# A change to a kernel

A Trainium2 kernel in raw Bass for eight cores. Each change is traced through the code before it is run; then its result is given, and at the end why.

## The inputs

From the reference program:

~~~python
kernel_name = 'mk_lm_tower_d1_tok_ids2048_r4_8c0732'
~~~

The reference program's inputs, by name, type and shape, before any split over the cores:

~~~text
x: int32 [8, 256]
L0_tok_emb: float32 [12500, 75]
L0_tok_W: float32 [75, 512]
L0_tok_b: float32 [512]
L0_attn_Wq: float32 [512, 512]
L0_attn_Wk: float32 [512, 512]
L0_attn_Wv: float32 [512, 512]
L0_attn_Wo: float32 [512, 512]
L0_attn_lambda_q1: float32 [16]
L0_attn_lambda_k1: float32 [16]
L0_attn_lambda_q2: float32 [16]
L0_attn_lambda_k2: float32 [16]
L0_attn_subln_weight: float32 [32]
L0_ffn_w13: float32 [2816, 512]
L0_ffn_w2: float32 [512, 1408]
L0_ffn_norm_w: float32 [1408]
~~~

## The kernel

This version passes the check below.

~~~python
import numpy as np
import concourse.bass as bass
from concourse import mybir
from concourse.alu_op_type import AluOpType as ALU
from contextlib import ExitStack
F32 = mybir.dt.float32
BF16 = mybir.dt.bfloat16
I32 = mybir.dt.int32
ACT = mybir.ActivationFunctionType
AX = mybir.AxisListType
CORES = 8
T, D, E = 256, 512, 75
E1 = E + 1
H, HD = 16, 16
VD = 2 * HD
F = 1408
P = 128
KD = D // P
KF = F // P
TT = T // P
HC = P // VD
NCH = H // HC
UNITS = TT * H
PAIRS = UNITS // 2
HH = H // 2
LAMBDA_INIT = 0.8 - 0.6 * float(np.exp(-0.3 * 12))
EPS = 1e-5
ROOT_D = float(np.sqrt(np.float32(D)))
ROUND = 1.5 * 2.0 ** 23
CHUNKS = [(0, 512), (512, 512), (1024, 384)]
NC = len(CHUNKS)
WARM_UPS = 20
HALF = D // 2
KEEP_UPS = 1
SLOTS = 6
IQ_HALVES = [(0, 6), (6, KF)]
W2_PIECES = [(0, 3), (3, 6), (6, 9), (9, KF)]
RSTD, AMAX, SCALE, INV, RMS, AMAX2, SCALE2, INV2, VAR, MS, MINUS = range(11)
def schedule():
    jobs = [("WU", 0), ("EC", 0), ("ET", 0), ("GW", (0, 0)), ("VT", 0), ("EM", 0), ("EM", 1), ("LN", 0), ("LN", 1), ("GW", (1, 0)), ("VS", 0),
            ("QK", 0), ("S", 0), ("LM", 0), ("QK", 1), ("LM", 1), ("GW", (0, 1)), ("GW", (1, 1))]
    early = {6: [("SQ", (0, 0))], 10: [("SQ", (0, 1))], 11: [("WO", (0, 0)), ("WO", (0, 1))], 14: [("SQ", (1, 0))]}
    middle = {
        6: [("MS", (0, 0))], 8: [("AT", (0, 0))], 10: [("MS", (0, 1))], 11: [("AT", (0, 1))], 12: [("L1", 0)], 13: [("L2", 0)], 14: [("MS", (1, 0))],
        15: [("AT", (1, 0))],
    }
    end = {
        0: [("GW", (2, 0)), ("GW", (2, 1)), ("V", 0), ("V", 1)], 1: [("QK", 2)], 3: [("QK", 3)],
        5: [("US", (0, 0))], 7: [("RB", (0, 0))],
        9: [("US", (0, 1))], 10: [("RB", (0, 1))], 11: [("WO", (0, 2)), ("WO", (0, 3))], 12: [("KU", 4)],
        13: [("KU", 6), ("US", (1, 0)), ("L3", 0)], 14: [("QT", 0), ("RB", (1, 0)), ("U1", (0, 0))], 15: [("U3", (0, 0)), ("G1", (0, 0))],
        16: [("U1", (0, 1))],
    }
    for t in range(PAIRS + 2):
        units = [u for u in (2 * t, 2 * t + 1) if u < UNITS]
        mixed = 1 <= t <= PAIRS
        if t + 1 < PAIRS:
            jobs += [("S", t + 1)]
        jobs += early.get(t, [])
        if units:
            jobs += [("MAX", t)]
        if mixed:
            jobs += [("RS", t - 1), ("RT", t - 1), ("MIX", t - 1)]
        jobs += [("EXP", u) for u in units]
        jobs += middle.get(t, [])
        if mixed:
            jobs += [("DT", t - 1)]
        if t >= 3 and t % 2 == 1:
            jobs += [("AV", t // 2 - 1)]
        jobs += end.get(t, [])
    jobs += [("US", (1, 1)), ("WO", (1, 0)), ("WO", (1, 1)), ("SQ", (1, 1)), ("MS", (1, 1)), ("G1", (0, 1)), ("U3", (0, 1)), ("RB", (1, 1)),
             ("AT", (1, 1)), ("G2", (0, 0)), ("G3", (0, 0)), ("WO", (1, 2)), ("WO", (1, 3)), ("L1", 1), ("U1", (0, 2)),
             ("L2", 1), ("L3", 1), ("GA", (0, 0)), ("G2", (0, 1)), ("G3", (0, 1)), ("G1", (0, 2)), ("U3", (0, 2)), ("QT", 1), ("GA", (0, 1)),
             ("G2", (0, 2)), ("G3", (0, 2)), ("U1", (1, 0)), ("GA", (0, 2)), ("U3", (1, 0)), ("I1", 0), ("I2", (0, 0)), ("I2", (0, 1)), ("G1", (1, 0)),
             ("G2", (1, 0)), ("G3", (1, 0)), ("U1", (1, 1)), ("IT", (0, 0)), ("U3", (1, 1)), ("IT", (0, 1)), ("GA", (1, 0)), ("G1", (1, 1)), ("G2", (1, 1)), ("G3", (1, 1)),
             ("U1", (1, 2)), ("U3", (1, 2)), ("GA", (1, 1)), ("G1", (1, 2)), ("DN", (0, 0)), ("DN", (0, 1)), ("G2", (1, 2)), ("G3", (1, 2)), ("GA", (1, 2)),
             ("I1", 1), ("I2", (1, 0)), ("I2", (1, 1)), ("IT", (1, 0)), ("IT", (1, 1)), ("Y", 0), ("DN", (1, 0)), ("DN", (1, 1)), ("Y", 1)]
    return jobs
SCHEDULE = schedule()
G_ORDER = [n for kind, n in SCHEDULE if kind == "GW"]
PE_KINDS = ("WU", "KU", "ET", "VT", "EM", "GW", "VS", "QK", "V", "S", "DT", "AV", "SQ", "RB", "WO", "QT", "U1", "U3", "IT", "DN")
FIXED_BANKS = {
    ("WU", 0): 0, ("ET", 0): 4, ("VT", 0): 6, ("EM", 0): 7, ("EM", 1): 5, ("VS", 0): 6, ("V", 0): 5, ("V", 1): 6,
    ("GW", (0, 0)): 0, ("GW", (1, 0)): 1, ("GW", (0, 1)): 7, ("GW", (1, 1)): 5, ("GW", (2, 0)): 7, ("GW", (2, 1)): 6,
    ("NORM", (0, 0)): 7, ("NORM", (0, 1)): 7, ("NORM", (1, 0)): 0, ("NORM", (1, 1)): 0,
    ("WO", 0): 7, ("WO", 1): 2, ("QT", 0): 7, ("QT", 1): 0,
    ("U1", (0, 0)): 1, ("U3", (0, 0)): 7, ("U1", (0, 1)): 3, ("U3", (0, 1)): 4, ("U1", (0, 2)): 5, ("U3", (0, 2)): 1,
    ("U1", (1, 0)): 3, ("U3", (1, 0)): 4, ("U1", (1, 1)): 5, ("U3", (1, 1)): 7, ("U1", (1, 2)): 1, ("U3", (1, 2)): 3,
    ("IT", (0, 0)): 0, ("IT", (0, 1)): 2, ("DN", 0): 6, ("IT", (1, 0)): 0, ("IT", (1, 1)): 2, ("DN", 1): 4,
}
BANK_OF_STAGE = {"SQ": "NORM", "MS": "NORM", "RB": "NORM", "AT": "NORM", "G1": "U1", "G2": "U3"}
def banks_of(kind, n):
    if kind in BANK_OF_STAGE:
        return [FIXED_BANKS[BANK_OF_STAGE[kind], n]]
    if kind == "S":
        return [2 * (n % 2), 2 * (n % 2) + 1]
    if kind in ("MAX", "EXP"):
        return [n % 4]
    if kind == "QK":
        return [(2, 3), (4, 6), (6, 7), (6, 7)][n]
    if kind == "DT":
        return [4]
    if kind == "KU":
        return [7]
    if kind == "AV":
        return [5 + n // 2 % 2]
    if kind in ("WO", "DN"):
        return [FIXED_BANKS[kind, n[0]]]
    return [FIXED_BANKS[kind, n]] if (kind, n) in FIXED_BANKS else []
def need(eng, sem, value):
    if value > 0:
        eng.wait_ge(sem, value)
class Steps:
    def __init__(self, eng, sem):
        self.eng, self.sem, self.done = eng, sem, 0
    def __call__(self, ins):
        self.done += 1
        ins.then_inc(self.sem, 1)
        self.eng.wait_ge(self.sem, self.done)
def build(nc, ids, emb, tok_w, tok_b, wq_t, wk_t, wv_t, wo_t, lams, subln, w13_t, w2_t, norm_w, out):
    with ExitStack() as ctx:
        def sb(name, shape, dt=F32):
            return ctx.enter_context(nc.sbuf_tensor(name, shape, dt))
        def sem(name):
            return ctx.enter_context(nc.semaphore(name))
        w13 = sb("w13", [P, KD, 2 * F])
        weights = sb("weights", [P, 3 * KD * D])
        wqkv = weights[:, :].rearrange("p (m k e) -> p m k e", m=3, k=KD)
        w2 = weights[:, D:D + KF * D].rearrange("p (k d) -> p k d", k=KF)
        wo = sb("wo", [P, KD, D])
        emb_w, emb_c, emb_ct = sb("emb_w", [E1, D]), sb("emb_c", [E1, D]), sb("emb_ct", [P, KD, E1])
        g = sb("g", [E1, 3, D])
        vecs, vec_t = sb("vecs", [P, TT, E1]), sb("vec_t", [E1, TT, P])
        vs, vs_t = sb("vs", [P, TT, E1]), sb("vs_t", [E1, TT, P])
        q_all, k_split, k_all = sb("q_all", [P, NCH, T]), sb("k_split", [P, NCH, 2, T]), sb("k_all", [P, T])
        probs, d_t = sb("probs", [P, SLOTS, 2, T]), sb("d_t", [P, 4, 2, TT, P])
        u_sq, a_t = sb("u_sq", [P, D]), sb("a_t", [P, KD, P])
        h, v = sb("h", [P, TT, D]), sb("v", [P, TT, D])
        xn, relu, gated = sb("xn", [P, TT, D]), sb("relu", [P, 2, 512]), sb("gated", [P, TT, F])
        q, q_t = sb("q", [P, D], BF16), sb("q_t", [P, TT, KD, P])
        iq, iq_t = sb("iq", [P, F], BF16), sb("iq_t", [P, TT, KF, P])
        norm_b = sb("norm_b", [P, F])
        ident, ident_b = sb("ident", [P, P]), sb("ident_b", [P, P], BF16)
        half_mask, head_mask = sb("half_mask", [P, 2]), sb("head_mask", [P, HC])
        idx = sb("idx", [P, TT], I32)
        stats, mv = sb("stats", [P, TT, 6]), sb("mv", [P, TT, 2])
        stats_e, mv_e = sb("stats_e", [E1, 6]), sb("mv_e", [E1, 2])
        var_eps, rstd = sb("var_eps", [P, TT]), sb("rstd", [P, TT])
        minus_half = sb("minus_half", [P, HH])
        neg_max, sums = sb("neg_max", [P, UNITS, 2]), sb("sums", [P, UNITS, 2])
        ratio = sb("ratio", [P, UNITS])
        ms, rms = sb("ms", [P, TT, H]), sb("rms", [P, TT, H])
        rms_wide = sb("rms_wide", [P, D // 2])
        col, sum_sq, amax_3 = sb("ffn_col", [P, TT, 11]), sb("sum_sq", [P, TT, NC]), sb("amax_3", [P, TT, NC])
        lam_in, lam_p = sb("lam_in", [P, 4, HD]), sb("lam_p", [P, 2, HD])
        lam_s, lam_e, neg_lam = sb("lam_s", [P, 2]), sb("lam_e", [P, 2]), sb("neg_lam", [P, 1])
        subln_col = sb("subln_col", [P, 1])
        scores = [ctx.enter_context(nc.psum_tensor(f"scores{n}", [P, 1024], F32)) for n in range(2)]
        bank = [scores[n // 2][:, n % 2 * 512:(n % 2 + 1) * 512] for n in range(4)]
        bank += [ctx.enter_context(nc.psum_tensor(f"bank{n}", [P, 512], F32)) for n in range(4, 8)]
        idx_in, gathered, emb_w_in = sem("idx_in"), [sem("gathered0"), sem("gathered1")], sem("emb_w_in")
        w_in = [[sem(f"w_in{m}{half}") for half in range(2)] for m in range(3)]
        wo_in = sem("wo_in")
        lam_in_ok, norm_in = sem("lam_in_ok"), sem("norm_in")
        w13_in, w2_in = [sem(f"w13_in{n}") for n in range(2 * NC)], [sem(f"w2_in{n}") for n in range(len(W2_PIECES))]
        ident_zero, ident_ok, ident_b_ok, ones_ok, half_ok = sem("ident_zero"), sem("ident_ok"), sem("ident_b_ok"), sem("ones_ok"), sem("half_ok")
        masks_ok = sem("masks_ok")
        lam_sums, lam_exp, subln_ok = sem("lam_sums"), sem("lam_exp"), sem("subln_ok")
        emb_c_ok, emb_turned, emb_ct_ok, g_done, g_ok = sem("emb_c_ok"), sem("emb_turned"), sem("emb_ct_ok"), sem("g_done"), sem("g_ok")
        vec_turned, vec_t_ok, emb_done, h_ok = sem("vec_turned"), sem("vec_t_ok"), sem("emb_done"), sem("h_ok")
        var_ok, rstd_ok, vs_ok, vs_turned, vs_t_ok = sem("var_ok"), sem("rstd_ok"), sem("vs_ok"), sem("vs_turned"), sem("vs_t_ok")
        q_done, k_done, q_all_ok, k_split_ok, k_all_ok = sem("q_done"), sem("k_done"), sem("q_all_ok"), sem("k_split_ok"), sem("k_all_ok")
        v_done, v_ok = sem("v_done"), sem("v_ok")
        scored, max_ok, exp_ok, mixed_ok = sem("scored"), sem("max_ok"), sem("exp_ok"), sem("mixed_ok")
        rs_ok, rt_ok = sem("rs_ok"), sem("rt_ok")
        d_turned, d_t_ok, av_done = sem("d_turned"), sem("d_t_ok"), sem("av_done")
        u_sq_ok, ssq_done, ms_ok, rms_ok, rms_turned, rms_wide_ok, a_t_ok, wo_done = (
            sem("u_sq_ok"), sem("ssq_done"), sem("ms_ok"), sem("rms_ok"), sem("rms_turned"), sem("rms_wide_ok"), sem("a_t_ok"), sem("wo_done"))
        mean_ok, centred_ok, scale_ok, rounded_ok = sem("mean_ok"), sem("centred_ok"), sem("scale_ok"), sem("rounded_ok")
        var2_ok, rstd2_ok, biased_ok, q_ok = sem("var2_ok"), sem("rstd2_ok"), sem("biased_ok"), sem("q_ok")
        q_turned, q_t_ok, x1_done, x3_done = sem("q_turned"), sem("q_t_ok"), sem("x1_done"), sem("x3_done")
        relu_ok, relu_sq_ok, gated_ok = sem("relu_ok"), sem("relu_sq_ok"), sem("gated_ok")
        sums_ok, inner_ok, ms2_ok, rms2_ok = sem("sums_ok"), sem("inner_ok"), sem("ms2_ok"), sem("rms2_ok")
        biased2_ok, iq_ok, iq_turned, iq_t_ok = sem("biased2_ok"), sem("iq_ok"), sem("iq_turned"), sem("iq_t_ok")
        down_done, y_ok, y_stored = sem("down_done"), sem("y_ok"), [sem("y_stored0"), sem("y_stored1")]
        dve_step = sem("dve_step")
        def w13_piece(w, n):
            c0, w_ = CHUNKS[n // 2]
            return w[:, :, (n % 2) * F + c0:(n % 2) * F + c0 + w_]
        block = ctx.enter_context(nc.Block())
        @block.sync
        def _(sp):
            sp.dma_start(idx[:, :], ids).then_inc(idx_in, 16)
            sp.dma_start(emb_w[0:E, :], tok_w).then_inc(emb_w_in, 16)
            sp.dma_start(emb_w[E:E1, :], tok_b).then_inc(emb_w_in, 16)
            def load_half(m, src, half):
                cols = slice(half * HALF, (half + 1) * HALF)
                sp.dma_start(wqkv[:, m, :, cols], src.rearrange("(k p) e -> p k e", p=P)[:, :, cols]).then_inc(w_in[m][half], 16)
            load_half(0, wq_t, 0)
            load_half(1, wk_t, 0)
            for i in range(TT):
                sp.wait_ge(gathered[i], 16)
            load_half(0, wq_t, 1)
            load_half(1, wk_t, 1)
            for n, lv in enumerate(lams):
                sp.dma_start(lam_in[:, n, :], lv.partition_broadcast(P)).then_inc(lam_in_ok, 16)
            for half in range(2):
                load_half(2, wv_t, half)
            for r in range(HC):
                sp.dma_start(subln_col[r * VD:(r + 1) * VD, :], subln).then_inc(lam_in_ok, 16)
            sp.dma_start(wo[:, :, :], wo_t.rearrange("(k p) e -> p k e", p=P)).then_inc(wo_in, 16)
            for n in range(2 * NC):
                sp.dma_start(w13_piece(w13, n), w13_piece(w13_t.rearrange("(k p) f -> p k f", p=P), n)).then_inc(w13_in[n], 16)
            sp.dma_start(norm_b[:, :], norm_w.partition_broadcast(P)).then_inc(norm_in, 16)
            sp.wait_ge(g_done, 6)
            for n, (k0, k1) in enumerate(W2_PIECES):
                sp.dma_start(w2[:, k0:k1, :], w2_t.rearrange("(k p) d -> p k d", p=P)[:, k0:k1, :]).then_inc(w2_in[n], 16)
            for i in range(TT):
                sp.wait_ge(y_ok, i + 1)
                sp.dma_start(out[i * P:(i + 1) * P, :], h[:, i, :]).then_inc(y_stored[i], 16)
            for i in range(TT):
                sp.wait_ge(y_stored[i], 16)
        @block.gpsimd
        def _(pool):
            pool.memset(ident[:, :], 0.0).then_inc(ident_zero, 1)
            pool.wait_ge(ident_zero, 1)
            pool.affine_select(out=ident[:, :], in_=ident[:, :], compare_op=ALU.not_equal, fill=1.0,
                               base=0, pattern=[[-1, P]], channel_multiplier=1).then_inc(ident_ok, 1)
            pool.wait_ge(ones_ok, 1)
            pool.wait_ge(idx_in, 16)
            for i in range(TT):
                pool.indirect_dma_start(out=vecs[:, i, 0:E], out_offset=None, in_=emb,
                                        in_offset=bass.IndirectOffsetOnAxis(ap=idx[:, i:i + 1], axis=0)).then_inc(gathered[i], 16)
            pool.wait_ge(ident_ok, 1)
            pool.tensor_copy(ident_b[:, :], ident[:, :]).then_inc(ident_b_ok, 1)
            pool.wait_ge(half_ok, 1)
            def rsqrt(dst, src, n, ready, level, done):
                pool.wait_ge(ready, level)
                pool.tensor_tensor(dst, src, minus_half[:, 0:n], ALU.pow).then_inc(done, 1)
            for kind, n in SCHEDULE:
                if kind == "LN":
                    rsqrt(rstd[:, n:n + 1], var_eps[:, n:n + 1], 1, var_ok, n + 1, rstd_ok)
                elif kind == "MS":
                    i, half = n
                    heads = slice(half * HH, (half + 1) * HH)
                    rsqrt(rms[:, i, heads], ms[:, i, heads], HH, ms_ok, 2 * i + half + 1, rms_ok)
                elif kind == "QK" and n >= 2:
                    pool.wait_ge(masks_ok, 2)
                    pool.wait_ge(k_all_ok, n - 1)
                    for a in range(2):
                        pool.tensor_scalar(k_split[:, n, a, :], k_all[:, :], half_mask[:, a:a + 1], None, ALU.mult).then_inc(k_split_ok, 1)
                elif kind == "L1":
                    rsqrt(col[:, n, RSTD:RSTD + 1], col[:, n, VAR:VAR + 1], 1, var2_ok, n + 1, rstd2_ok)
                elif kind == "I1":
                    rsqrt(col[:, n, RMS:RMS + 1], col[:, n, MS:MS + 1], 1, ms2_ok, n + 1, rms2_ok)
                elif kind == "G3" and n != (1, NC - 1):
                    i, c = n
                    c0, w = CHUNKS[c]
                    if n == (0, 0):
                        pool.wait_ge(norm_in, 16)
                    pool.wait_ge(sums_ok, NC * i + c + 1)
                    pool.tensor_tensor(gated[:, i, c0:c0 + w], gated[:, i, c0:c0 + w], norm_b[:, c0:c0 + w], ALU.mult).then_inc(inner_ok, 1)
        @block.scalar
        def _(act):
            activation = nc.scalar.activation
            for kind, n in SCHEDULE:
                b = [bank[k] for k in banks_of(kind, n)]
                if kind == "ET":
                    act.wait_ge(emb_turned, 1)
                    activation(emb_ct[:, :, :], b[0][:, 0:KD * E1].rearrange("p (k e) -> p k e", k=KD), ACT.Copy).then_inc(emb_ct_ok, 1)
                elif kind == "VT":
                    act.wait_ge(vec_turned, 1)
                    activation(vec_t[:, :, :], b[0][0:E1, 0:T].rearrange("p (i t) -> p i t", i=TT), ACT.Copy).then_inc(vec_t_ok, 1)
                elif kind == "GW":
                    m, half = n
                    act.wait_ge(g_done, G_ORDER.index(n) + 1)
                    activation(g[:, m, half * HALF:(half + 1) * HALF], b[0][0:E1, 0:HALF], ACT.Copy,
                               scale=ROOT_D * (HD ** -0.5 if m == 0 else 1.0)).then_inc(g_ok, 1)
                elif kind == "VS":
                    act.wait_ge(vs_turned, 1)
                    activation(vs_t[:, :, :], b[0][0:E1, 0:T].rearrange("p (i t) -> p i t", i=TT), ACT.Copy).then_inc(vs_t_ok, 1)
                    for i in range(TT):
                        act.wait_ge(var_ok, i + 1)
                        activation(h[:, i, :], bank[FIXED_BANKS["EM", i]][:, :], ACT.Copy, scale=ROOT_D).then_inc(h_ok, 1)
                elif kind == "QK":
                    act.wait_ge(q_done, n + 1)
                    activation(q_all[:, n, :], b[0][:, 0:T], ACT.Copy).then_inc(q_all_ok, 1)
                elif kind == "V":
                    act.wait_ge(v_done, n + 1)
                    activation(v[:, n, :], b[0][:, :], ACT.Copy).then_inc(v_ok, 1)
                elif kind == "LM" and n == 1:
                    act.wait_ge(lam_sums, 1)
                    activation(lam_e[:, :], lam_s[:, :], ACT.Exp).then_inc(lam_exp, 1)
                elif kind == "EXP":
                    act.wait_ge(max_ok, n // 2 + 1)
                    need(act, d_turned, (n - SLOTS) // 2 + 1)
                    for a in range(2):
                        activation(probs[:, n % SLOTS, a, :], b[0][:, a * T:(a + 1) * T], ACT.Exp, bias=neg_max[:, n, a:a + 1],
                                   accum_out=sums[:, n, a:a + 1]).then_inc(exp_ok, 1)
                elif kind == "DT":
                    act.wait_ge(d_turned, n + 1)
                    need(act, av_done, n // 2 - 1)
                    activation(d_t[:, n % 4, :, :, :], b[0][:, :].rearrange("p (u j t) -> p u j t", u=2, j=TT), ACT.Copy).then_inc(d_t_ok, 1)
                elif kind == "US":
                    i, half = n
                    cols = slice(half * T, (half + 1) * T)
                    act.wait_ge(av_done, NCH * i + NCH // 2 * (half + 1))
                    need(act, ssq_done, 2 * (i - 1) + half + 1)
                    activation(u_sq[:, cols], bank[5 + half][:, 0:T], ACT.Square).then_inc(u_sq_ok, 1)
                elif kind == "RB":
                    i, half = n
                    act.wait_ge(rms_turned, 2 * i + half + 1)
                    need(act, a_t_ok, 2 * i + half)
                    act.wait_ge(subln_ok, 1)
                    activation(rms_wide[:, :], b[0][:, 0:T], ACT.Copy, scale=subln_col[:, 0:1]).then_inc(rms_wide_ok, 1)
                elif kind == "L1":
                    act.wait_ge(mean_ok, n + 1)
                    activation(xn[:, n, :], h[:, n, :], ACT.Identity, bias=col[:, n, MINUS:MINUS + 1]).then_inc(centred_ok, 1)
                elif kind == "L3":
                    act.wait_ge(scale_ok, n + 1)
                    activation(xn[:, n, :], xn[:, n, :], ACT.Copy, scale=col[:, n, SCALE:SCALE + 1], bias=ROUND).then_inc(rounded_ok, 1)
                    act.wait_ge(biased_ok, n + 1)
                    need(act, q_turned, n)
                    activation(q[:, :], xn[:, n, :], ACT.Copy, bias=-ROUND).then_inc(q_ok, 1)
                elif kind == "QT":
                    act.wait_ge(q_turned, n + 1)
                    activation(q_t[:, n, :, :], b[0][:, :].bitcast(BF16)[:, 0:D].rearrange("p (k t) -> p k t", k=KD), ACT.Copy).then_inc(q_t_ok, 1)
                elif kind == "G1":
                    i, c = n
                    c0, w = CHUNKS[c]
                    k = NC * i + c
                    act.wait_ge(x1_done, k + 1)
                    gate = relu[:, k % 2, 0:w]
                    need(act, sums_ok, k - 1)
                    activation(gate, b[0][:, 0:w], ACT.Relu, scale=col[:, i, INV:INV + 1]).then_inc(relu_ok, 1)
                    act.wait_ge(relu_ok, k + 1)
                    activation(gate, gate, ACT.Square).then_inc(relu_sq_ok, 1)
                elif kind == "G3":
                    i, c = n
                    c0, w = CHUNKS[c]
                    k = NC * i + c
                    act.wait_ge(gated_ok, k + 1)
                    activation(relu[:, k % 2, 0:w], gated[:, i, c0:c0 + w], ACT.Square, accum_out=sum_sq[:, i, c:c + 1]).then_inc(sums_ok, 1)
                elif kind == "I2":
                    i, half = n
                    k0, k1 = IQ_HALVES[half]
                    act.wait_ge(biased2_ok, 2 * i + half + 1)
                    need(act, iq_turned, 2 * (i - 1) + half + 1)
                    activation(iq[:, k0 * P:k1 * P], gated[:, i, k0 * P:k1 * P], ACT.Copy, bias=-ROUND).then_inc(iq_ok, 1)
                elif kind == "IT":
                    i, half = n
                    k0, k1 = IQ_HALVES[half]
                    act.wait_ge(iq_turned, 2 * i + half + 1)
                    activation(iq_t[:, i, k0:k1, :], b[0][:, :].bitcast(BF16)[:, 0:(k1 - k0) * P].rearrange("p (k t) -> p k t", t=P),
                               ACT.Copy).then_inc(iq_t_ok, 1)
        @block.vector
        def _(dve):
            vec = nc.vector
            step = Steps(dve, dve_step)
            vec.memset(vecs[:, :, :], 1.0).then_inc(ones_ok, 1)
            vec.memset(minus_half[:, :], -0.5).then_inc(half_ok, 1)
            dve.wait_ge(ident_ok, 1)
            vec.tensor_reduce(half_mask[:, :], ident[:, :].rearrange("p (b a s) -> p a b s", b=HC, a=2), AX.XY, ALU.add).then_inc(masks_ok, 1)
            vec.tensor_reduce(head_mask[:, :], ident[:, :].rearrange("p (b e) -> p b e", b=HC), AX.X, ALU.add).then_inc(masks_ok, 1)
            def c_(i, k):
                return col[:, i, k:k + 1]
            for kind, n in SCHEDULE:
                b = [bank[k] for k in banks_of(kind, n)]
                if kind == "EC":
                    dve.wait_ge(emb_w_in, 32)
                    step(vec.bn_stats(stats_e[:, :], emb_w[:, :]))
                    step(vec.bn_aggr(mv_e[:, :], stats_e[:, :]))
                    vec.tensor_scalar(emb_c[:, :], emb_w[:, :], mv_e[:, 0:1], None, ALU.subtract).then_inc(emb_c_ok, 1)
                elif kind == "LN":
                    dve.wait_ge(emb_done, n + 1)
                    step(vec.bn_stats(stats[:, n, :], bank[FIXED_BANKS["EM", n]][:, :]))
                    step(vec.bn_aggr(mv[:, n, :], stats[:, n, :]))
                    vec.tensor_scalar(var_eps[:, n:n + 1], mv[:, n, 1:2], float(D), EPS, ALU.mult, ALU.add).then_inc(var_ok, 1)
                elif kind == "VS":
                    for i in range(TT):
                        dve.wait_ge(rstd_ok, i + 1)
                        vec.tensor_scalar(vs[:, i, :], vecs[:, i, :], rstd[:, i:i + 1], None, ALU.mult).then_inc(vs_ok, 1)
                elif kind == "QK":
                    dve.wait_ge(masks_ok, 2)
                    dve.wait_ge(k_done, n + 1)
                    if n < 2:
                        for a in range(2):
                            vec.tensor_scalar(k_split[:, n, a, :], b[1][:, 0:T], half_mask[:, a:a + 1], None, ALU.mult).then_inc(k_split_ok, 1)
                    else:
                        need(dve, k_split_ok, 2 * n if n > 2 else 0)
                        vec.tensor_copy(k_all[:, :], b[1][:, 0:T]).then_inc(k_all_ok, 1)
                elif kind == "LM" and n == 0:
                    dve.wait_ge(lam_in_ok, 16 * (len(lams) + HC))
                    step(vec.tensor_tensor(lam_p[:, :, :], lam_in[:, 0:4:2, :], lam_in[:, 1:4:2, :], ALU.mult))
                    vec.tensor_reduce(lam_s[:, :], lam_p[:, :, :], AX.X, ALU.add).then_inc(lam_sums, 1)
                    vec.tensor_scalar(subln_col[:, :], subln_col[:, :], 1.0 - LAMBDA_INIT, None, ALU.mult).then_inc(subln_ok, 1)
                elif kind == "LM":
                    dve.wait_ge(lam_exp, 1)
                    step(vec.tensor_tensor(neg_lam[:, :], lam_e[:, 1:2], lam_e[:, 0:1], ALU.subtract))
                    step(vec.tensor_scalar(neg_lam[:, :], neg_lam[:, :], -LAMBDA_INIT, None, ALU.add))
                elif kind == "MAX":
                    dve.wait_ge(scored, n + 1)
                    vec.tensor_reduce(neg_max[:, 2 * n:2 * n + 2, :].rearrange("p u a -> p (u a)"), scores[n % 2][:, :].rearrange("p (a t) -> p a t", a=4),
                                      AX.X, ALU.max, negate=True).then_inc(max_ok, 1)
                elif kind == "RS":
                    dve.wait_ge(exp_ok, 4 * (n + 1))
                    us = slice(2 * n, 2 * n + 2)
                    vec.reciprocal(ratio[:, us], sums[:, us, 1]).then_inc(rs_ok, 1)
                elif kind == "RT":
                    dve.wait_ge(rs_ok, n + 1)
                    us = slice(2 * n, 2 * n + 2)
                    vec.scalar_tensor_tensor(out=ratio[:, us], in0=sums[:, us, 0], scalar=neg_lam[:, 0:1], in1=ratio[:, us],
                                             op0=ALU.mult, op1=ALU.mult).then_inc(rt_ok, 1)
                elif kind == "MIX":
                    dve.wait_ge(rt_ok, n + 1)
                    for u in (2 * n, 2 * n + 1):
                        p1, p2 = probs[:, u % SLOTS, 0, :], probs[:, u % SLOTS, 1, :]
                        vec.scalar_tensor_tensor(out=p1, in0=p2, scalar=ratio[:, u:u + 1], in1=p1,
                                                 op0=ALU.mult, op1=ALU.add).then_inc(mixed_ok, 1)
                elif kind == "MS":
                    i, half = n
                    heads, us = slice(half * HH, (half + 1) * HH), slice(i * H + half * HH, i * H + (half + 1) * HH)
                    step(vec.scalar_tensor_tensor(out=ms[:, i, heads], in0=sums[:, us, 0], scalar=EPS, in1=sums[:, us, 0], op0=ALU.mult, op1=ALU.mult))
                    dve.wait_ge(ssq_done, 2 * i + half + 1)
                    vec.scalar_tensor_tensor(out=ms[:, i, heads], in0=b[0][:, T:T + HH], scalar=1.0 / VD, in1=ms[:, i, heads],
                                             op0=ALU.mult, op1=ALU.add).then_inc(ms_ok, 1)
                elif kind == "AT":
                    i, half = n
                    dve.wait_ge(rms_wide_ok, 2 * i + half + 1)
                    need(dve, wo_done, i)
                    vec.tensor_tensor(a_t[:, 2 * half:2 * half + 2, :].rearrange("p k t -> p (k t)"), bank[5 + half][:, 0:T], rms_wide[:, :],
                                      ALU.mult).then_inc(a_t_ok, 1)
                elif kind == "L1":
                    dve.wait_ge(wo_done, n + 1)
                    dve.wait_ge(h_ok, n + 1)
                    step(vec.tensor_tensor(h[:, n, :], bank[FIXED_BANKS["WO", n]][:, :], h[:, n, :], ALU.add))
                    step(vec.bn_stats(stats[:, n, :], h[:, n, :]))
                    step(vec.bn_aggr(mv[:, n, :], stats[:, n, :]))
                    vec.tensor_scalar(c_(n, MINUS), mv[:, n, 0:1], -1.0, None, ALU.mult).then_inc(mean_ok, 1)
                    vec.tensor_scalar(c_(n, VAR), mv[:, n, 1:2], EPS, None, ALU.add).then_inc(var2_ok, 1)
                elif kind == "L2":
                    dve.wait_ge(centred_ok, n + 1)
                    step(vec.tensor_reduce(c_(n, AMAX), xn[:, n, :], AX.X, ALU.max, apply_absolute_value=True))
                    dve.wait_ge(rstd2_ok, n + 1)
                    step(vec.tensor_scalar(c_(n, AMAX), c_(n, AMAX), c_(n, RSTD), 1e-5, ALU.mult, ALU.max))
                    step(vec.reciprocal(c_(n, SCALE), c_(n, AMAX)))
                    vec.tensor_scalar(c_(n, SCALE), c_(n, SCALE), 127.0, c_(n, RSTD), ALU.mult, ALU.mult).then_inc(scale_ok, 1)
                    vec.tensor_scalar(c_(n, INV), c_(n, AMAX), 1.0 / 127.0, None, ALU.mult)
                elif kind == "L3":
                    dve.wait_ge(rounded_ok, n + 1)
                    vec.tensor_scalar(xn[:, n, :], xn[:, n, :], ROUND + 127.0, ROUND - 128.0, ALU.min, ALU.max).then_inc(biased_ok, 1)
                elif kind == "G2":
                    i, c = n
                    c0, w = CHUNKS[c]
                    k = NC * i + c
                    dve.wait_ge(x3_done, k + 1)
                    dve.wait_ge(relu_sq_ok, k + 1)
                    vec.scalar_tensor_tensor(out=gated[:, i, c0:c0 + w], in0=b[0][:, 0:w], scalar=c_(i, INV), in1=relu[:, k % 2, 0:w],
                                             op0=ALU.mult, op1=ALU.mult).then_inc(gated_ok, 1)
                elif kind == "G3" and n == (1, NC - 1):
                    i, c = n
                    c0, w = CHUNKS[c]
                    dve.wait_ge(sums_ok, NC * i + c + 1)
                    step(vec.tensor_tensor(gated[:, i, c0:c0 + w], gated[:, i, c0:c0 + w], norm_b[:, c0:c0 + w], ALU.mult))
                elif kind == "GA":
                    i, c = n
                    c0, w = CHUNKS[c]
                    if n != (1, NC - 1):
                        dve.wait_ge(inner_ok, NC * i + c + 1)
                    step(vec.tensor_reduce(amax_3[:, i, c:c + 1], gated[:, i, c0:c0 + w], AX.X, ALU.max, apply_absolute_value=True))
                elif kind == "I1":
                    dve.wait_ge(sums_ok, NC * (n + 1))
                    step(vec.tensor_reduce(c_(n, MS), sum_sq[:, n, :], AX.X, ALU.add))
                    vec.tensor_scalar(c_(n, MS), c_(n, MS), 1.0 / F, EPS, ALU.mult, ALU.add).then_inc(ms2_ok, 1)
                    step(vec.tensor_reduce(c_(n, AMAX2), amax_3[:, n, :], AX.X, ALU.max))
                    dve.wait_ge(rms2_ok, n + 1)
                    step(vec.tensor_scalar(c_(n, AMAX2), c_(n, AMAX2), c_(n, RMS), 1e-5, ALU.mult, ALU.max))
                    step(vec.reciprocal(c_(n, SCALE2), c_(n, AMAX2)))
                    vec.tensor_scalar(c_(n, INV2), c_(n, AMAX2), 1.0 / 127.0, None, ALU.mult)
                    step(vec.tensor_scalar(c_(n, SCALE2), c_(n, SCALE2), 127.0, c_(n, RMS), ALU.mult, ALU.mult))
                elif kind == "I2":
                    i, half = n
                    k0, k1 = IQ_HALVES[half]
                    part = gated[:, i, k0 * P:k1 * P]
                    step(vec.tensor_scalar(part, part, c_(i, SCALE2), 127.0, ALU.mult, ALU.min))
                    vec.tensor_scalar(part, part, -128.0, ROUND, ALU.max, ALU.add).then_inc(biased2_ok, 1)
                elif kind == "Y":
                    dve.wait_ge(down_done, n + 1)
                    vec.scalar_tensor_tensor(out=h[:, n, :], in0=bank[FIXED_BANKS["DN", n]][:, :], scalar=c_(n, INV2), in1=h[:, n, :],
                                             op0=ALU.mult, op1=ALU.add).then_inc(y_ok, 1)
        @block.tensor
        def _(pe):
            matmul, transpose = nc.tensor.matmul, nc.tensor.transpose
            ident_high = ident[:, :].bitcast(BF16).rearrange("p (d x) -> p d x", x=2)[:, :, 1]
            wq_high = weights[:, 0:D].bitcast(BF16).rearrange("p (d x) -> p d x", x=2)[:, :, 1]
            def freed(kind, n):
                return {"ET": lambda: (emb_ct_ok, 1), "VT": lambda: (vec_t_ok, 1), "EM": lambda: (h_ok, n + 1), "GW": lambda: (g_ok, G_ORDER.index(n) + 1),
                        "VS": lambda: (vs_t_ok, 1), "V": lambda: (v_ok, n + 1), "S": lambda: (exp_ok, 4 * (n + 1)),
                        "DT": lambda: (d_t_ok, n + 1), "AV": lambda: (a_t_ok, n // 2 + 1), "NORM": lambda: (rms_wide_ok, 2 * n[0] + n[1] + 1),
                        "WO": lambda: (var2_ok, n[0] + 1), "QT": lambda: (q_t_ok, n + 1), "U1": lambda: (relu_ok, NC * n[0] + n[1] + 1),
                        "U3": lambda: (gated_ok, NC * n[0] + n[1] + 1), "IT": lambda: (iq_t_ok, 2 * n[0] + n[1] + 1),
                        "DN": lambda: (y_ok, n[0] + 1)}[kind]()
            holder = {}
            for kind, n in SCHEDULE:
                if kind not in PE_KINDS:
                    continue
                b = [bank[k] for k in banks_of(kind, n)]
                stage = {"SQ": "NORM", "RB": "NORM"}.get(kind, kind)
                for a, k in enumerate(banks_of(kind, n)):
                    held = holder.get(k)
                    same_sum = held and stage == held[0] and (kind == "AV" and n // 2 == held[1] // 2 or kind == "RB" and n == held[1]
                                                              or kind in ("WO", "DN") and n[0] == held[1][0])
                    if held and held[0] == "QK":
                        if held[2] == 0:
                            pe.wait_ge(q_all_ok, held[1] + 1)
                        else:
                            pe.wait_ge(*((k_split_ok, 2 * (held[1] + 1)) if held[1] < 2 else (k_all_ok, held[1] - 1)))
                    elif held and held[0] not in ("WU", "KU") and not same_sum:
                        pe.wait_ge(*freed(*held[:2]))
                    holder[k] = (stage, n, a)
                if kind == "KU":
                    for _ in range(n):
                        matmul(b[0][:, :], wq_high[:, 0:P], wq_high, start=True, stop=True)
                elif kind == "WU":
                    pe.wait_ge(ident_ok, 1)
                    for _ in range(WARM_UPS):
                        matmul(b[0][:, 0:2 * P], ident_high, ident[:, :].bitcast(BF16), start=True, stop=True)
                elif kind == "ET":
                    pe.wait_ge(emb_c_ok, 1)
                    for k in range(KD):
                        last = transpose(b[0][:, k * E1:(k + 1) * E1], emb_c[:, k * P:(k + 1) * P], ident[0:E1, 0:E1])
                    last.then_inc(emb_turned, 1)
                elif kind == "VT":
                    for i in range(TT):
                        pe.wait_ge(gathered[i], 16)
                        last = transpose(b[0][0:E1, i * P:(i + 1) * P], vecs[:, i, :], ident[:, :])
                    last.then_inc(vec_turned, 1)
                elif kind == "EM":
                    pe.wait_ge(vec_t_ok, 1)
                    pe.wait_ge(emb_w_in, 32)
                    matmul(b[0][:, :], vec_t[:, n, :], emb_w[:, :], start=True, stop=True).then_inc(emb_done, 1)
                elif kind == "GW":
                    m, half = n
                    pe.wait_ge(emb_ct_ok, 1)
                    pe.wait_ge(w_in[m][half], 16)
                    for k in range(KD):
                        last = matmul(b[0][0:E1, 0:HALF], emb_ct[:, k, :], wqkv[:, m, k, half * HALF:(half + 1) * HALF], start=(k == 0), stop=(k == KD - 1))
                    last.then_inc(g_done, 1)
                elif kind == "VS":
                    for i in range(TT):
                        pe.wait_ge(vs_ok, i + 1)
                        last = transpose(b[0][0:E1, i * P:(i + 1) * P], vs[:, i, :], ident[:, :])
                    last.then_inc(vs_turned, 1)
                elif kind == "QK":
                    pe.wait_ge(vs_t_ok, 1)
                    pe.wait_ge(g_ok, G_ORDER.index((1, n // 2)) + 1)
                    vs_all = vs_t[:, :, :].rearrange("p i t -> p (i t)")
                    matmul(b[1][:, 0:T], g[:, 1, n * P:(n + 1) * P], vs_all, start=True, stop=True).then_inc(k_done, 1)
                    matmul(b[0][:, 0:T], g[:, 0, n * P:(n + 1) * P], vs_all, start=True, stop=True).then_inc(q_done, 1)
                elif kind == "V":
                    pe.wait_ge(g_ok, 6)
                    matmul(b[0][:, :], vs_t[:, n, :], g[:, 2, :], start=True, stop=True).then_inc(v_done, 1)
                elif kind == "S":
                    i, m = divmod(n, HH)
                    c = 2 * m // HC
                    pe.wait_ge(q_all_ok, c + 1)
                    pe.wait_ge(k_split_ok, 2 * (c + 1))
                    for _ in range(KEEP_UPS if n > 0 else 0):
                        matmul(b[0][:, :], wq_high[:, 0:P], wq_high, start=True, stop=True)
                    for s in range(2):
                        rows = slice((2 * m + s) % HC * VD, ((2 * m + s) % HC + 1) * VD)
                        last = matmul(b[s][:, :], q_all[rows, c, i * P:(i + 1) * P], k_split[rows, c, :, :].rearrange("p a t -> p (a t)"),
                                      start=True, stop=True)
                    last.then_inc(scored, 1)
                elif kind == "DT":
                    for s in range(2):
                        u = 2 * n + s
                        pe.wait_ge(mixed_ok, u + 1)
                        for j in range(TT):
                            last = transpose(b[0][:, (s * TT + j) * P:(s * TT + j + 1) * P], probs[:, u % SLOTS, 0, j * P:(j + 1) * P], ident[:, :])
                    last.then_inc(d_turned, 1)
                elif kind == "AV":
                    pe.wait_ge(d_t_ok, 2 * (n + 1))
                    pe.wait_ge(v_ok, TT)
                    c = n % NCH
                    for j in range(TT):
                        for r in range(HC):
                            hd, rows = HC * c + r, slice(r * VD, (r + 1) * VD)
                            last = matmul(b[0][rows, c % 2 * P:(c % 2 + 1) * P], v[:, j, hd * VD:(hd + 1) * VD], d_t[:, (2 * n + r // 2) % 4, r % 2, j, :],
                                          start=(j == 0), stop=(j == TT - 1))
                    last.then_inc(av_done, 1)
                elif kind == "SQ":
                    i, half = n
                    pe.wait_ge(u_sq_ok, 2 * i + half + 1)
                    pe.wait_ge(masks_ok, 2)
                    for k in range(2):
                        c0 = half * T + k * P
                        last = matmul(b[0][:, T + k * HC:T + (k + 1) * HC], u_sq[:, c0:c0 + P], head_mask[:, :], start=True, stop=True)
                    last.then_inc(ssq_done, 1)
                elif kind == "RB":
                    i, half = n
                    pe.wait_ge(rms_ok, 2 * i + half + 1)
                    for k in range(2):
                        for r in range(HC):
                            hd = half * HH + k * HC + r
                            last = matmul(b[0][r * VD:(r + 1) * VD, k * P:(k + 1) * P], rms[:, i, hd:hd + 1].to_broadcast([P, VD]), ident[:, :],
                                          start=True, stop=True)
                    last.then_inc(rms_turned, 1)
                elif kind == "WO":
                    i, k = n
                    pe.wait_ge(a_t_ok, 2 * i + k // 2 + 1)
                    pe.wait_ge(wo_in, 16)
                    last = matmul(b[0][:, :], a_t[:, k, :], wo[:, k, :], start=(k == 0), stop=(k == KD - 1))
                    if k == KD - 1:
                        last.then_inc(wo_done, 1)
                elif kind == "QT":
                    pe.wait_ge(q_ok, n + 1)
                    pe.wait_ge(ident_b_ok, 1)
                    turned = b[0][:, :].bitcast(BF16)
                    for k in range(KD):
                        last = transpose(turned[:, k * P:(k + 1) * P], q[:, k * P:(k + 1) * P], ident_b[:, :])
                    last.then_inc(q_turned, 1)
                elif kind in ("U1", "U3"):
                    i, c = n
                    part, done = (0, x1_done) if kind == "U1" else (1, x3_done)
                    c0, w = CHUNKS[c]
                    pe.wait_ge(q_t_ok, i + 1)
                    pe.wait_ge(w13_in[2 * c + part], 16)
                    cols = slice(part * F + c0, part * F + c0 + w)
                    for k in range(KD):
                        last = matmul(b[0][:, 0:w], q_t[:, i, k, :], w13[:, k, cols], start=(k == 0), stop=(k == KD - 1))
                    last.then_inc(done, 1)
                elif kind == "IT":
                    i, half = n
                    k0, k1 = IQ_HALVES[half]
                    pe.wait_ge(iq_ok, 2 * i + half + 1)
                    turned = b[0][:, :].bitcast(BF16)
                    for k in range(k0, k1):
                        last = transpose(turned[:, (k - k0) * P:(k - k0 + 1) * P], iq[:, k * P:(k + 1) * P], ident_b[:, :])
                    last.then_inc(iq_turned, 1)
                elif kind == "DN":
                    i, half = n
                    pe.wait_ge(iq_t_ok, 2 * i + half + 1)
                    for k in range(*IQ_HALVES[half]):
                        pe.wait_ge(w2_in[[k < e for _, e in W2_PIECES].index(True)], 16)
                        last = matmul(b[0][:, :], iq_t[:, i, k, :], w2[:, k, :], start=(k == 0), stop=(k == KF - 1))
                    if half == 1:
                        last.then_inc(down_done, 1)
def kernel(**inputs):
    import concourse.bacc as bacc
    from concourse.bass_utils import run_bass_kernel_spmd
    a = {k: np.asarray(v) for k, v in inputs.items()}
    t = lambda w: np.ascontiguousarray(w.T)
    arrays = {
        "emb": a["L0_tok_emb"], "tok_w": a["L0_tok_W"], "tok_b": a["L0_tok_b"].reshape(1, D),
        "wq_t": t(a["L0_attn_Wq"]), "wk_t": t(a["L0_attn_Wk"]), "wv_t": t(a["L0_attn_Wv"]), "wo_t": t(a["L0_attn_Wo"]),
        "lq1": a["L0_attn_lambda_q1"], "lk1": a["L0_attn_lambda_k1"],
        "lq2": a["L0_attn_lambda_q2"], "lk2": a["L0_attn_lambda_k2"],
        "subln": a["L0_attn_subln_weight"].reshape(VD, 1),
        "w13_t": t(a["L0_ffn_w13"]), "w2_t": t(a["L0_ffn_w2"]), "norm_w": a["L0_ffn_norm_w"],
    }
    arrays = {k: np.ascontiguousarray(v) for k, v in arrays.items()}
    of_core = [dict(arrays, ids=t(a["x"][core].reshape(TT, P))) for core in range(CORES)]
    nc = bacc.Bacc("TRN2", target_bir_lowering=False, num_devices=1)
    d = {k: nc.dram_tensor(k, v.shape, mybir.dt.from_np(v.dtype), kind="ExternalInput").ap() for k, v in of_core[0].items()}
    out = nc.dram_tensor("h_out", (T, D), F32, kind="ExternalOutput").ap()
    build(nc, d["ids"], d["emb"], d["tok_w"], d["tok_b"], d["wq_t"], d["wk_t"], d["wv_t"], d["wo_t"],
          [d["lq1"], d["lk1"], d["lq2"], d["lk2"]], d["subln"], d["w13_t"], d["w2_t"], d["norm_w"], out)
    r = run_bass_kernel_spmd(nc, of_core, core_ids=list(range(CORES)))
    return np.stack([r.results[core]["h_out"] for core in range(CORES)])
~~~

## The check

Each version is built for the chip and then run in the instruction-level simulator with its race detector on. The run must end, and the outputs must be finite and agree with the reference within bounds. A version can fail by a data race, a semaphore race, a deadlock, NaN or inf, wrong values, a read of memory that it has not written, or a refusal by the build. The simulator fills memory that was never written with NaN and refuses most reads of bytes that still belong to an earlier tile.

## Change 1, to the kernel above

~~~diff
--- before.py
+++ after.py
@@ -38,14 +38,14 @@
 RSTD, AMAX, SCALE, INV, RMS, AMAX2, SCALE2, INV2, VAR, MS, MINUS = range(11)
 def schedule():
     jobs = [("WU", 0), ("EC", 0), ("ET", 0), ("GW", (0, 0)), ("VT", 0), ("EM", 0), ("EM", 1), ("LN", 0), ("LN", 1), ("GW", (1, 0)), ("VS", 0),
-            ("QK", 0), ("S", 0), ("LM", 0), ("QK", 1), ("LM", 1), ("GW", (0, 1)), ("GW", (1, 1))]
+            ("QK", 0), ("QE", 0), ("S", 0), ("LM", 0), ("LM", 1)]
     early = {6: [("SQ", (0, 0))], 10: [("SQ", (0, 1))], 11: [("WO", (0, 0)), ("WO", (0, 1))], 14: [("SQ", (1, 0))]}
     middle = {
-        6: [("MS", (0, 0))], 8: [("AT", (0, 0))], 10: [("MS", (0, 1))], 11: [("AT", (0, 1))], 12: [("L1", 0)], 13: [("L2", 0)], 14: [("MS", (1, 0))],
+        2: [("QE", 2)], 3: [("QE", 3)], 6: [("MS", (0, 0))], 8: [("AT", (0, 0))], 10: [("MS", (0, 1))], 11: [("AT", (0, 1))], 12: [("L1", 0)], 13: [("L2", 0)], 14: [("MS", (1, 0))],
         15: [("AT", (1, 0))],
     }
     end = {
-        0: [("GW", (2, 0)), ("GW", (2, 1)), ("V", 0), ("V", 1)], 1: [("QK", 2)], 3: [("QK", 3)],
+        0: [("QK", 1), ("QE", 1), ("GW", (0, 1)), ("GW", (1, 1))], 1: [("QK", 2), ("GW", (2, 0)), ("GW", (2, 1))], 2: [("QK", 3), ("V", 0)],
         5: [("US", (0, 0))], 7: [("RB", (0, 0))],
         9: [("US", (0, 1))], 10: [("RB", (0, 1))], 11: [("WO", (0, 2)), ("WO", (0, 3))], 12: [("KU", 4)],
         13: [("KU", 6), ("US", (1, 0)), ("L3", 0)], 14: [("QT", 0), ("RB", (1, 0)), ("U1", (0, 0))], 15: [("U3", (0, 0)), ("G1", (0, 0))],
@@ -65,6 +65,8 @@
         jobs += middle.get(t, [])
         if mixed:
             jobs += [("DT", t - 1)]
+        if t == 3:
+            jobs += [("V", 1)]
         if t >= 3 and t % 2 == 1:
             jobs += [("AV", t // 2 - 1)]
         jobs += end.get(t, [])
@@ -81,7 +83,7 @@
 PE_KINDS = ("WU", "KU", "ET", "VT", "EM", "GW", "VS", "QK", "V", "S", "DT", "AV", "SQ", "RB", "WO", "QT", "U1", "U3", "IT", "DN")
 FIXED_BANKS = {
     ("WU", 0): 0, ("ET", 0): 4, ("VT", 0): 6, ("EM", 0): 7, ("EM", 1): 5, ("VS", 0): 6, ("V", 0): 5, ("V", 1): 6,
-    ("GW", (0, 0)): 0, ("GW", (1, 0)): 1, ("GW", (0, 1)): 7, ("GW", (1, 1)): 5, ("GW", (2, 0)): 7, ("GW", (2, 1)): 6,
+    ("GW", (0, 0)): 0, ("GW", (1, 0)): 1, ("GW", (0, 1)): 7, ("GW", (1, 1)): 5, ("GW", (2, 0)): 5, ("GW", (2, 1)): 5,
     ("NORM", (0, 0)): 7, ("NORM", (0, 1)): 7, ("NORM", (1, 0)): 0, ("NORM", (1, 1)): 0,
     ("WO", 0): 7, ("WO", 1): 2, ("QT", 0): 7, ("QT", 1): 0,
     ("U1", (0, 0)): 1, ("U3", (0, 0)): 7, ("U1", (0, 1)): 3, ("U3", (0, 1)): 4, ("U1", (0, 2)): 5, ("U3", (0, 2)): 1,
@@ -96,7 +98,7 @@
         return [2 * (n % 2), 2 * (n % 2) + 1]
     if kind in ("MAX", "EXP"):
         return [n % 4]
-    if kind == "QK":
+    if kind in ("QK", "QE"):
         return [(2, 3), (4, 6), (6, 7), (6, 7)][n]
     if kind == "DT":
         return [4]
@@ -244,7 +246,7 @@
                     i, half = n
                     heads = slice(half * HH, (half + 1) * HH)
                     rsqrt(rms[:, i, heads], ms[:, i, heads], HH, ms_ok, 2 * i + half + 1, rms_ok)
-                elif kind == "QK" and n >= 2:
+                elif kind == "QE" and n >= 2:
                     pool.wait_ge(masks_ok, 2)
                     pool.wait_ge(k_all_ok, n - 1)
                     for a in range(2):
@@ -282,7 +284,7 @@
                     for i in range(TT):
                         act.wait_ge(var_ok, i + 1)
                         activation(h[:, i, :], bank[FIXED_BANKS["EM", i]][:, :], ACT.Copy, scale=ROOT_D).then_inc(h_ok, 1)
-                elif kind == "QK":
+                elif kind == "QE":
                     act.wait_ge(q_done, n + 1)
                     activation(q_all[:, n, :], b[0][:, 0:T], ACT.Copy).then_inc(q_all_ok, 1)
                 elif kind == "V":
@@ -380,7 +382,7 @@
                     for i in range(TT):
                         dve.wait_ge(rstd_ok, i + 1)
                         vec.tensor_scalar(vs[:, i, :], vecs[:, i, :], rstd[:, i:i + 1], None, ALU.mult).then_inc(vs_ok, 1)
-                elif kind == "QK":
+                elif kind == "QE":
                     dve.wait_ge(masks_ok, 2)
                     dve.wait_ge(k_done, n + 1)
                     if n < 2:
~~~

### Trace

1. The diff, in order.
- Prefix jobs: `("QE", 0)` is added after `("QK", 0)`. `("QK", 1)`, `("GW", (0, 1))` and `("GW", (1, 1))` leave the prefix. S 0 still precedes LM 0 and LM 1.
- `middle`: QE 2 goes into t=2 and QE 3 into t=3.
- `end`: t=0 gets QK 1, QE 1, GW(0,1), GW(1,1). t=1 gets QK 2, GW(2,0), GW(2,1). t=2 gets QK 3, V 0.
- The t == 3 branch adds V 1 after DT 2 and before AV 0.
- `FIXED_BANKS`: GW(2,0) moves from bank 7 to 5, GW(2,1) from 6 to 5.
- `banks_of`: QE takes QK's banks.
- Pool, scalar and vector: the evacuations of q and k are keyed on QE instead of QK, touching `q_all`, `k_split`, `k_all` and their semaphores.

2. The tensor order, written out: WU, ET, GW(0,0), VT, EM 0, EM 1, GW(1,0), VS, QK 0, S 0, S 1, QK 1, GW(0,1), GW(1,1), S 2, DT 0, QK 2, GW(2,0), GW(2,1), S 3, DT 1, QK 3, V 0, S 4, DT 2, V 1, AV 0. QE is not in `PE_KINDS`, so the tensor loop skips it.

3. Do the counts by `G_ORDER` still hold? The order is (0,0), (1,0), (0,1), (1,1), (2,0), (2,1), the same sequence in the tensor and scalar streams. QK 1 reads columns 128 to 255 of `g`, half 0, and waits for g_ok 2. QK 2 and QK 3 read half 1 and wait for g_ok 4. V waits for 6. Each count covers the halves read.

4. Are the banks freed before reuse?
- S 1 on banks 2 and 3, held by QK 0: q_all_ok 1 and k_split_ok 2.
- QK 1 on bank 4 after ET: emb_ct_ok 1. On bank 6 after VS: vs_t_ok 1.
- GW(0,1) on bank 7 after EM 0: h_ok 1. GW(1,1) on bank 5 after EM 1: h_ok 2. The scalar copy waits for var_ok, so the vector reads are past as well.
- DT 0 on bank 4 after QK 1: q_all_ok 2.
- QK 2 on bank 6: k_split_ok 4. On bank 7: g_ok 3.
- GW(2,0) on bank 5: g_ok 4. GW(2,1) on bank 5: g_ok 5, since `same_sum` does not name GW.
- QK 3 on bank 6: q_all_ok 3. On bank 7: k_all_ok 1.
- V 0 on bank 5: g_ok 6. V 1 on bank 6: q_all_ok 4. AV 0 on bank 5: v_ok 1. SQ(0,0) on bank 7: k_all_ok 2.
Every handover has its wait.

5. Can the streams wait in a circle? GW(2,1) needs scalar GW(2,0), which follows EXP 2, EXP 3 and DT 0. EXP 3 needs max_ok 2 from S 1, and DT 0 is already issued on tensor. QK 3 needs scalar QE 2, which follows EXP 5. EXP 5 needs MAX 2 from S 2. Vector QE 2 follows MIX 1, which needs exp_ok 8 and rt_ok 2. V 1 needs scalar QE 3, behind EXP 7. That needs MAX 3 from S 3 and d_turned 1. All these producers come earlier. No circle.

6. Are the operands of S ready? S n uses c = m // 2. S 1 has c = 0 and needs q_all_ok 1, k_split_ok 2. S 2 has c = 1 and needs 2 and 4, given by QE 1 at the end of t=0. S 4 has c = 2 and needs 3 and 6, given by scalar QE 2 and Pool QE 2. S 6 needs 4 and 8, from QE 3. Vector QE 3 overwrites `k_all` only after `need(dve, k_split_ok, 6)`. Pool's increments follow k_all_ok, which the vector engine raises after its own four k_split increments, so no wait at 2 or 4 can be met by Pool.

7. The keep-up matmul inside S reads a buffer of its own. The lines are `for _ in range(KEEP_UPS if n > 0 else 0):` and `matmul(b[0][:, :], wq_high[:, 0:P], wq_high, start=True, stop=True)`. `wq_high` is `weights[:, 0:D]` viewed as high halves: elements 0 to 511 of m=0, k=0. S 0 skips it. S 1 runs it once, with all 512 columns as the moving operand.

8. Who writes those columns? `load_half(0, wq_t, 0)` writes e = 0 to 255 of each k and increments w_in[0][0]. `load_half(0, wq_t, 1)` writes e = 256 to 511 and increments w_in[0][1]. So `weights[:, 256:512]` is written by the second DMA alone. Which tensor wait covers it? Only `pe.wait_ge(w_in[m][half], 16)` under GW, for (0,1). That job was in the prefix, ahead of S 1. It now comes at the end of t=0, after S 1.

9. Does another chain order it? Before S 1, tensor has waited on ident_ok, emb_c_ok, emb_ct_ok, w_in[0][0], w_in[1][0], gathered 0 and 1, emb_w_in, vec_t_ok, vs_ok, vs_t_ok, g_ok 1 and 2, q_all_ok 1, k_split_ok 2. None of the producers behind these waits for w_in[0][1]. In the sync stream the half-1 load is issued after `sp.wait_ge(gathered[i], 16)`, so gathered is raised before it and gives the opposite of what is needed. LM 0 waits for lam_in_ok, from DMAs issued later, but S 1 on tensor does not wait for LM 0. The read and the DMA write of `weights[:, 256:512]` are unordered.

10. Does the discarded result excuse the read? The product goes to bank 2 and the score matmul overwrites it with `start=True`, so output values are unaffected, even by NaN. The access itself is still an SBUF read against a DMA write. By time, the load may well have landed by S 1, after QK 0 and its evacuation; that makes a read of unwritten bytes less likely, while the missing order remains on every schedule.

11. The remaining reader of that region: the w2 load starts at `weights[:, D:]` after g_done 6, past all six GW jobs, and does not touch columns 0 to 511. Later keep-ups from S 2 on follow GW(0,1) and are covered.

12. Weighing: banks, counts and the stream order close. The one fault is S 1's keep-up matmul reading the second half of wq's first block before any wait on w_in[0][1]. It is certain as a missing order. A read of unwritten memory would be the timing-dependent face of the same fault. The forecast is a data race on `weights` between tensor's read and the sync queue's DMA.

Verdict before the run: it fails with a data race (chance of passing: 4 in 100).

### Result

The version failed with a data race.

~~~text
RaceCondition: Single-core race (core 0)
READ(weights) without proper synchronization with prior op WRITE(weights) that updates w_in01 to 16, but this READ only waited on w_in01 >= 0. The prior op is SDMA packets on HWDGE queue of SP (qSPDynamicHW) engines 0,1,2,3,4,5,6,7,8,9,10,11,12,13,14,15 (#5 on engine 0).
Prior Instruction I-59 :  SP DMACopy wait:S[gathered1]>=16 out=[dt.float32@weights_set+256:[[6144, 128], [512, 4], [1, 256]]] in=[dt.float32@wq_t_set+256:[[512, 128], [65536, 4], [1, 256]]] queue=qSPDynamicHW mode=Copy oob_is_err=True cce_op=AluOpType.bypass single_packet=False ant_dge_precooked=True  update:S[w_in01]+=16
Current Instruction I-870 :  PE Matmult wait:S[k_split_ok]>=2 out=[dt.float32@scores1_set:[[1024, 128], [1, 512]]] in=[dt.bfloat16@weights_set+1:[[12288, 128], [2, 512]], dt.bfloat16@weights_set+1:[[12288, 128], [2, 128]]] start_tensor_calc=True stop_tensor_calc=True tile_size=(128, 128) tile_position=(0, 0) 
~~~

## Trying a fix

Steps 8 and 9 found it: I-870 is S 1's keep-up matmul over `wq_high`, I-59 the DMA into `weights` from element 256, counted by w_in01, on which tensor has waited >= 0. S 1 must skip that read; a wait would tie S 1 to the load.

~~~diff
--- before.py
+++ after.py
@@ -568,5 +568,5 @@
                     pe.wait_ge(q_all_ok, c + 1)
                     pe.wait_ge(k_split_ok, 2 * (c + 1))
-                    for _ in range(KEEP_UPS if n > 0 else 0):
+                    for _ in range(KEEP_UPS if n > 1 else 0):
                         matmul(b[0][:, :], wq_high[:, 0:P], wq_high, start=True, stop=True)
                     for s in range(2):
~~~

S 0 and S 1 now read nothing of `weights`. From S 2 on, GW(0,1) has already waited for w_in01 at 16 on the tensor stream, and both KU jobs come later still. The dropped product carried no semaphore increment, and the score matmul overwrote it, so counts and values stay. The remaining risk is a second fault behind the first one among the moved QK, QE, GW and V jobs; their bank handovers and counts close when recounted. Chance of passing: 93 in 100.

The patched version passed the check.

The run confirms that dropping S 1's keep-up cures the fault and leaves no second one in the simulator; the patched version was not run on a chip. It gives up that one keep-up, and the moved jobs stay as the change placed them. "S 1 must skip that read" is too strong: a keep-up over `wq_high[:, 0:HALF]` would read only bytes that `w_in[0][0]` covers, for which GW (0, 0) already waits.

## Why change 1 failed

The rule that decides comes from the Trainium skill's DMA page: once a transfer's full increment has arrived, its data has landed, so a read of that data has to be ordered after this. Before the change GW (0, 1) stood in the prefix, and its wait came ahead of S 1 in the tensor stream.

The code indicates that a chip would keep correct values: the product is discarded, because the next matmul writes all 512 columns of bank 2 with `start=True`.

The trace in hindsight. The forecast was right, by the real cause. Steps 7 to 9 decided it: the operand's width, the DMA that fills its second half, and the missing wait.

Step 7 has a false phrase. It says the keep-up "reads a buffer of its own"; it reads `weights`, which also holds the q, k and v weights and later w2. Step 8 uses the right buffer. Step 11 calls the w2 load a "remaining reader of that region"; it is a DMA that writes `weights` from column D on, and it neither reads nor writes columns 0 to 511, as the same step goes on to say.

Recounting the bank handovers, the `g_ok` levels of 2, 4 and 6 and the `k_split_ok` levels confirms them. The patched version keeps all of these and passes, which settles for the simulator the doubts in steps 3 to 6 and step 11.

To carry over. When jobs that wait for a DMA are moved later, list every remaining earlier read of the bytes it fills, including warm-up matmuls whose results are discarded, and find the wait that each one still has.
